# A change to a kernel

A Trainium2 kernel in raw Bass. Each change is traced through the code before it is run; then its result is given, and at the end why.

## The inputs

The reference program's inputs, by name, type and shape:

~~~text
L0_attn_x: float32 [16, 256, 128]
L0_attn_W1: float32 [128, 128]
L0_attn_b1: float32 [128]
L0_attn_W2: float32 [128, 128]
L0_attn_b2: float32 [128]
L0_attn_Wg: float32 [3072, 128]
L0_attn_bg: float32 [3072]
L0_attn_Wo: float32 [128, 1024]
L0_attn_bo: float32 [128]
L0_ffn_keys: float32 [16, 128]
L0_ffn_w1: float32 [16, 512, 128]
L0_ffn_b1: float32 [16, 512]
L0_ffn_w2: float32 [16, 128, 512]
L0_ffn_b2: float32 [16, 128]
L0_ffn_rw: float32 [16, 128]
L0_ffn_rb: float32 [16]
L1_attn_Wq: float32 [128, 128]
L1_attn_Wk: float32 [128, 128]
L1_attn_Wv: float32 [128, 128]
L1_attn_Wo: float32 [128, 128]
L1_attn_bo: float32 [128]
L1_attn_Aq: float32 [16, 128]
L1_attn_Bq: float32 [128, 16]
L1_attn_Ak: float32 [16, 128]
L1_attn_Bk: float32 [128, 16]
L1_attn_Av: float32 [16, 128]
L1_attn_Bv: float32 [128, 16]
L1_attn_Ao: float32 [16, 128]
L1_attn_Bo: float32 [128, 16]
L1_ffn_wf: float32 [128, 128]
L1_ffn_uf: float32 [128, 128]
L1_ffn_bf: float32 [128]
L1_ffn_wi: float32 [128, 128]
L1_ffn_ui: float32 [128, 128]
L1_ffn_bi: float32 [128]
L1_ffn_wc: float32 [128, 128]
L1_ffn_uc: float32 [128, 128]
L1_ffn_bc: float32 [128]
L1_ffn_wo: float32 [128, 128]
L1_ffn_uo: float32 [128, 128]
L1_ffn_bo: float32 [128]
L1_ffn_in_c: float32 [128]
~~~

## The kernel

This version passes the check below. Parts that the changes do not touch are left out, as marked.

~~~python
import concourse.bass as bass
from concourse import mybir
from contextlib import ExitStack
DT = mybir.dt
fp32, bf16, i32, u32 = DT.float32, DT.bfloat16, DT.int32, DT.uint32
ACT = mybir.ActivationFunctionType
ALU = mybir.AluOpType
B, N, D = 16, 256, 128
TOK = B * N
TT = N // 128
H, DH = 16, 64
PAIRS = H // 2
WINDOW = 64
SCALE0 = DH ** -0.5
E, TOPK, F = 16, 4, 512
FC = F // 128
H1, DH1 = 16, 8
SCALE1 = DH1 ** -0.5
RANK, LORA = 16, 1.0 / 16
NPART = 3
MROW = 64
NMAX = NPART * H // 2
BIG = 1.0e30
EPS = 1e-5
GT = 128
# ... lines 26 to 32 stand in the diff
WCOLS = WA + WB
def batch_loop(eng, front, end, back, body):
    for b in range(front):
        body(b)
    with eng.Fori(front, end) as b:
        body(b)
    for b in range(end, end + back):
        body(b)
# ... lines 41 to 44 left out
    def before(self, b, k=0):
# ... lines 46 to 74 left out
def build(nc, t, out):
    ctx = ExitStack()
    with ctx:
        def sb(name, shape, dt=fp32, c=ctx):
            return c.enter_context(nc.sbuf_tensor(name, shape, dt))
        def sem(name):
            return ctx.enter_context(nc.semaphore(name))
        psum = ctx.enter_context(nc.psum_tensor("psum", [128, 8 * 512], fp32))
        bank = [psum[:, i * 512:(i + 1) * 512] for i in range(8)]
        ident = sb("ident", [128, 128])
        x_all = sb("x_all", [128, B * TT, D])
        wall = sb("wall", [128, E, WCOLS])
        posf_all = sb("posf_all", [128, B * TT * TOPK])
        pos_all = sb("pos_all", [128, B * TT * TOPK], u32)
        gate_all = sb("gate_all", [128, B, TT * TOPK])
        count = sb("count", [128, E])
        first_row = sb("first_row", [128, E])
# ... lines 92 to 94 left out
        delta = sb("delta", [128, E])
# ... lines 96 to 165 left out
        cw = sb("cw", [128, 4, D])
        cwqk = sb("cwqk", [128, 2, D])
        lora_a = sb("lora_a", [RANK, 4, D])
        lora_b = sb("lora_b", [RANK, 4, D])
        gw = sb("gw", [128, 4, D])
        gu = sb("gu", [128, 4, D])
        gcol = sb("gcol", [128, 4])
        bo1 = sb("bo1", [128, D])
        bo2 = sb("bo2", [128, D])
        identb = sb("identb", [128, 128], bf16)
# ... lines 176 to 180 left out
        shift = qst[0][:, :, :].rearrange("q h n -> q (h n)").bitcast(fp32).rearrange("q (n e) -> q n e", e=E)
# ... lines 182 to 184 left out
        c2 = sb("c2", [128, N])
        e2 = ExitStack()
        xg = sb("xg", [128, 4, D], c=e2)
        xgT = sb("xgT", [128, 4, GT], c=e2)
        wA = sb("wA", [128, 4, WA], c=e2)
        wB = sb("wB", [128, 4, WB], c=e2)
# ... lines 191 to 199 stand in the diff
        x2T = sb("x2T", [128, 3, N])
        parts = sb("parts", [128, NPART, 2 * N], bf16)
        rest = sb("rest", [128, 2 * N])
# ... lines 203 to 223 left out
        UP = [psum[:, 0:1024], psum[:, 1024:2048]]
# ... lines 225 to 227 left out
        ys = nc.dram_tensor("ys", (NT * GT, D), fp32, kind="Internal").ap()
# ... lines 229 to 231 left out
        names = """w_in xT_in0 xT_in1 xT_in2 xT_in3 wg_in rest_in x_in wall_in cst cst2 went_on hA_mm hA_act hB_mm h_ready
            qk_mm q_ev k_ev v_mm v_ev hv_ready
            scores shifted_ready exps rinv_ready pn_ready pn1_ready pt_mm ptA_ev ptB_ev pv_mm ot_ev wo_mm yT_ev
            m_y var_ready pow_ready x1c_ready m_x x1T_ready m_l mask_ready m_r pos_ready xsq_ready x1_kept scat exp_w top_ready
            ksq_ready rmat_ready a_done plan_ready zrow_ready plan_out plan_in pad_in
# ... lines 237 to 243 stand in the diff
        def is_pair(b, p, off):
            return 0 <= 8 * b + p + off < 8 * B if isinstance(b, int) else True
        def is_batch(b, off):
            return 0 <= b + off < B if isinstance(b, int) else True
        def need(eng, name, n):
            if not isinstance(n, int) or n > 0:
                eng.wait_ge(s[name], n)
        def need_alone(eng, name, n):
            if not isinstance(n, int) or n > 0:
                eng.wait_ge(s[name], n)
                eng.sem_inc(s["went_on"], 1)
# ... lines 255 to 259 left out
        def has(b, off):
            return 0 <= b + off < B if isinstance(b, int) else True
# ... lines 262 to 268 left out
        OB, TO, MIS = bank[5][:, 0:N], bank[5][:, N:2 * N], [bank[6], bank[7]]
# ... lines 270 to 274 left out
            need(eng, f"free{use[0]}", tally[use[0]].before(b, use[1] + done))
        def need_x2T_x3T(eng, b):
            need(eng, f"free{TX[0]}", tally[TX[0]].before(b))
# ... lines 278 to 284 stand in the diff
        block = ctx.enter_context(nc.Block())
        NCH = TOK // 512
        @block.sync
        def _(sp):
            def load(dst, src, signal):
                dst = dst[:, :, :] if len(dst.shape) == 3 else dst[:, :]
                sp.dma_start(dst, t[src]).then_inc(s[signal], 16)
            for dst, src in ((w1, "w1T"), (w2, "w2T"), (cols, "colsA")):
                load(dst, src, "w_in")
            for c in range(4):
                sp.dma_start(hT[:, c * (TOK // 4):(c + 1) * (TOK // 4)], t["xT"][:, c * (TOK // 4):(c + 1) * (TOK // 4)]).then_inc(s[f"xT_in{c}"], 16)
            load(wg, "wgT", "wg_in")
            for dst, src in ((ident, "ident"), (bv, "bvB"), (keysT, "keysT"), (rwT, "rwT"), (rconst, "rbB"), (wo, "woT")):
# ... lines 298 to 303 stand in the diff
            sp.wait_ge(s["plan_ready"], 1)
            sp.dma_start(plan_d, plan2[:, :, :].rearrange("q k c -> q (k c)")).then_inc(s["plan_out"], 16)
            sp.wait_ge(s["zrow_ready"], 1)
            for e in range(3):
                pad(sp, e)
            sp.wait_ge(s["plan_out"], 16)
            sp.dma_start(plan[:, :], plan_d.rearrange("(o t) c -> o (t c)", o=1)).then_inc(s["plan_in"], 16)
            for e in range(3, E // 2):
                pad(sp, e)
            sp.wait_ge(s["plan_in"], 16)
            sp.wait_ge(s["pad_in"], 16 * (E + 1))
            sp.wait_ge(s["a_done"], 4)
            def row_of(n):
                at = 2 * n + 1
                src = plan[0:1, at:at + 1] if isinstance(n, int) else plan[0:1, bass.ds(at, 1)]
                return sp.value_load(src, min_val=0, max_val=DUMMY)
            def load_rows(n, buf):
                need_alone(sp, "tin_mm", n - 3)
                sp.dma_start(xg[:, buf, :], xs[bass.ds(row_of(n), GT), :]).then_inc(s[f"xg_in{buf}"], 16)
            def store_rows(n, buf):
                need_alone(sp, "yrow_ready", n + 2)
                need_alone(sp, "ys_out", 8 * n)
                sp.dma_start(ys[bass.ds(n * GT, 2 * GT), :].rearrange("(a p) d -> p a d", a=2), yrow[:, buf:buf + 2, :]).then_inc(s["ys_out"], 16)
# ... lines 327 to 343 stand in the diff
                    spread_maxima(b, TMB, par, 1)
                if has(b, 2):
                    load = (par + 2) % 3
                    need_alone(sp, "parts_ready", b + 3)
                    need_alone(sp, "stk", 16 * NSTK * (b + 2))
                    for w in range(2):
                        sp.dma_start(qkd[w].rearrange("a r n -> r a n"), parts[:, :, w * N:(w + 1) * N]).then_inc(s["qkd_out"], 16)
# ... lines 351 to 354 left out
                    for qa in range(NPART):
                        count = NPART - qa
                        sp.dma_start(kst[load][DH1 * n:DH1 * (n + count), :, :], rows[1, 0:DH1 * count, :, :]).then_inc(s["stk"], 16)
                        for k in range(count):
                            sp.dma_start(qst[load][DH1 * (n + k):DH1 * (n + k + 1), :, :], rows[0, DH1 * qa:DH1 * (qa + 1), :, :]).then_inc(s["stk"], 16)
                        n += count
                    sp.dma_start(qst[load][MROW:MROW + NMAX, :, :], no_maxima).then_inc(s["stk"], 16)
                if has(b, 1):
                    spread_maxima(b, TMA, (par + 1) % 3, 0)
            def spread_maxima(b, use, slot, half):
                need_alone(sp, f"free{use[0]}", tally[use[0]].before(b, use[1] + 1))
                hh = H1 // 2
                sp.dma_start(qst[slot][MROW:MROW + NMAX, half * hh:half * hh + hh, :],
                             mrow[:, half, :].rearrange("q (o n) -> q o n", o=1).to_broadcast([NMAX, hh, N])).then_inc(s["mrow_in"], 16)
            no_maxima = zeros.bitcast(bf16).rearrange("(q h) n -> q h n", h=H1)
            sp.wait_ge(s["zeros_out"], 16 * NMAX * H1 // 128)
            sp.wait_ge(s["cleared"], 2)
            attention_loop(sp, attention)
            for c in range(B // 4):
                sp.wait_ge(s["fin_ready"], c + 1)
                sp.dma_start(out[c * 4 * N:(c + 1) * 4 * N, :].rearrange("(n p) d -> p n d", p=128), x_all[:, 8 * c:8 * c + 8, :]).then_inc(s["out_done"], 16)
            sp.wait_ge(s["out_done"], 16 * B // 4)
        @block.gpsimd
        def _(pool):
# ... lines 379 to 394 left out
            g.memset(count[:, :], 0.0).then_inc(s["cst"], 1)
# ... lines 396 to 402 left out
            def body(b):
                for p in range(8):
                    if p == 5 and is_batch(b, 1):
                        need(pool, "v_mm", 4 * b + 4)
                        g.tensor_copy(hV[:, :], hT[:, bass.ds((b + 1) * N, N)]).then_inc(s["hv_ready"], 1)
# ... lines 408 to 410 left out
                    if p == 5 and is_batch(b, -1):
                        need(pool, "x1c_ready", b)
                        g.tensor_copy(x_all[:, bass.ds((b - 1) * TT, TT), :], x1c[:, :, :]).then_inc(s["x1_kept"], 1)
                    if p < 4 and is_batch(b, -2):
                        if p == 0:
                            need_alone(pool, "pos_ready", b - 1)
                        for k in (2 * p, 2 * p + 1):
                            nc.gpsimd.indirect_dma_start(
                                out=xs, out_offset=bass.IndirectOffsetOnAxis(pos[:, k:k + 1], 0),
                                in_=x1c[:, k // TOPK, :], in_offset=None).then_inc(s["scat"], 16)
                    if is_pair(b, p, 0):
                        par = p % 2
                        for h in range(2):
                            need_alone(pool, "rinv_ready", 2 * pair(b, p) + (h + 1))
                            for it in range(TT - h):
                                n = 2 * h + it
                                x = P[:, par, it, h, 0:(N - WINDOW if it == 0 else N)]
                                g.tensor_scalar(x, x, rinv[:, par, n:n + 1], None, ALU.mult).then_inc(s["pn_ready"], 1)
            batch_loop(pool, 2, B - 1, 3, body)
            pool.wait_ge(s["scat"], 16 * B * TT * TOPK)
# ... lines 431 to 436 left out
            def select_rows():
                rows = kst[0][MROW:MROW + NMAX, :, :]
                g.drain()
                for half in range(2):
                    r = rows[:, half * H1 // 2:(half + 1) * H1 // 2, :]
                    for k in range(NPART):
                        g.affine_select(out=r, in_=r, compare_op=ALU.not_equal, fill=1.0, base=-k * H1 // 2,
                                        pattern=[[-1, H1 // 2], [0, N]], channel_multiplier=1)
                        g.drain()
            def select_copy(k):
                g.drain()
# ... lines 448 to 457 stand in the diff
                g.drain()
                w //= 2
            g.tensor_tensor(at, at, shift[:, :, 0:1], ALU.add)
            g.drain()
            g.tensor_copy(pos_all[:, :], posf_all[:, :])
# ... lines 463 to 470 left out
            g.memset(v32[:, :, :, :, DH1:DH1 + 1], 1.0).then_inc(s["cleared"], 1)
            pool.wait_ge(s["wB_ready"], NT)
            clear(2)
# ... lines 474 to 502 stand in the diff
                    g.tensor_copy(x_all[:, bass.ds((b - 1) * TT, TT), :], x3c[:, :, :]).then_inc(s["x3_kept"], 1)
                if has(b, 3):
# ... lines 505 to 513 stand in the diff
            def new_state(b):
                if has(b, -2):
                    need_alone(pool, "gate_act", b - 1)
                    g.tensor_scalar(tf[:, :], tf[:, :], 1.0, 0.5, ALU.add, ALU.mult)
                    g.tensor_scalar(ti[:, :], ti[:, :], 1.0, None, ALU.add)
                    g.drain()
                    g.tensor_tensor(c2[:, :], c2[:, :], tf[:, :], ALU.mult)
                    g.tensor_tensor(tg[:, :], tg[:, :], ti[:, :], ALU.mult)
# ... lines 522 to 540 stand in the diff
            g.tensor_tensor(xo, xo, per_batch(state), ALU.add).then_inc(s["h_pre_last"], 1)
            for c in range(GROUPS):
                if c == 1:
                    pool.wait_ge(s["h_act"], GROUPS)
                    g.tensor_tensor(xt, xt, xo, ALU.add).then_inc(s["last_sum"], 1)
                pool.wait_ge(s["var3_ready"], c + 1)
                g.tensor_tensor(rstd2[:, c, :], ve2[:, c, :], minus_half[:, :], ALU.pow).then_inc(s["pow3_ready"], 1)
        @block.tensor
        def _(pe):
            mm = nc.tensor.matmul
            pe.wait_ge(s["w_in"], 48)
            def qk(b, p, n):
# ... lines 553 to 558 left out
                mm(J[:, N:2 * N], wg[:, H * DH + r * 128:H * DH + (r + 1) * 128], tok, start=True, stop=True).then_inc(s["qk_mm"], 1)
            def vproj(nv, half, jt):
                need(pe, "v_ev", nv)
                c0 = 2 * H * DH + half * 512
                mm(M[:, :], hV[:, jt * 128:(jt + 1) * 128], wg[:, c0:c0 + 512], start=True, stop=True).then_inc(s["v_mm"], 1)
            for c in range(NCH + 1):
                if c < NCH:
# ... lines 566 to 569 left out
                    mm(bank[c % 2][:, :], w1[:, :], hT[:, c * 512:(c + 1) * 512], start=True, stop=True).then_inc(s["hA_mm"], 1)
                if c >= 1:
# ... lines 572 to 574 left out
                    mm(bank[2 + c % 2][:, :], w2[:, :], h1[:, (c - 1) % 2, :], start=True, stop=True).then_inc(s["hB_mm"], 1)
# ... lines 576 to 582 left out
            mm(M[:, 0:E], ones[:, :], ksq[:, :], start=True, stop=True).then_inc(s["ksq_ready"], 1)
# ... lines 584 to 588 left out
            def body(b):
                for p in range(8):
                    par, par1 = p % 2, (p - 1) % 2
# ... lines 592 to 655 left out
            def after_attention(b, p):
# ... lines 657 to 671 left out
                if p == 7:
# ... lines 673 to 677 left out
                    mm(M[:, E:2 * E], onesb[:, :], mask[:, 0, :], start=False, stop=True)
                    mm(M[:, 2 * E:3 * E], onesb[:, :], mask[:, 0, :], start=True, stop=False)
                    mm(M[:, 2 * E:3 * E], onesb[:, :], mask[:, 1, :], start=False, stop=True).then_inc(s["m_r"], 1)
            batch_loop(pe, 2, B - 1, 2, body)
            pe.wait_ge(s["wall_in"], 16)
# ... lines 683 to 688 stand in the diff
                need(pe, f"xg_in{buf}", loads)
# ... lines 690 to 716 stand in the diff
                        need(pe, "wB_ready", n - 1)
                        need(pe, "yrow_ready", n - 3)
# ... lines 719 to 725 stand in the diff
                nxt = (par + 1) % 3
                for p in range(8):
                    if has(b, 0):
# ... lines 729 to 736 left out
                    off, j = quad(b, p)
                    if p % 2 == 0 and has(b, off):
# ... lines 739 to 742 left out
                        for jt in range(TT):
                            for r in range(4):
                                hd = 4 * j + r
                                last = mm(OB[32 * r:32 * r + 32, 0:N], v32[:, vpar, jt, hd, :], pc[:, hd // 2 % 4, r % 2, jt, :],
                                          start=(jt == 0), stop=(jt == TT - 1))
                        last.then_inc(s["pv_full"], 1)
                    if p == 4 and has(b, -2):
# ... lines 750 to 755 stand in the diff
                    if p % 2 == 1 and has(b, off):
                        need(pe, "o_free", 4 * b + (p - 1) // 2)
                        for it in range(TT):
                            last = nc.tensor.transpose(TO[:, it * 128:(it + 1) * 128], oTc[:, it * 128:(it + 1) * 128], ident[:, :])
# ... lines 760 to 762 left out
                    if p == 1 and has(b, 2):
                        need_free(pe, b, QK)
                        need_x2T_x3T(pe, b)
                        mm(shared(QK)[:, 0:N], cwqk[:, 0, :], x2T[:, (par + 2) % 3, :], start=True, stop=True)
                        mm(shared(QK)[:, N:2 * N], cwqk[:, 1, :], x2T[:, (par + 2) % 3, :], start=True, stop=True).then_inc(s[f"full{QK[0]}"], 1)
                    if p == 2 and has(b, -1):
                        need_free(pe, b, TOT)
                        need(pe, "to_free", 4 * b)
# ... lines 771 to 777 stand in the diff
                        last.then_inc(s[f"full{VP[0]}"], 1)
                    if p == 3 and has(b, -1):
                        need_free(pe, b, WO)
# ... lines 781 to 824 left out
            pe.wait_ge(s["scan_done"], B + 1)
            for it in range(TT):
                last = mm(SB[0][:, it * D:(it + 1) * D], c2[:, it * 128:(it + 1) * 128], gu[:, 3, :], start=True, stop=True)
            last.then_inc(s["state_mm"], 1)
        @block.scalar
        def _(act):
            sc = nc.scalar
            act.wait_ge(s["w_in"], 48)
            def qk_evac(b, p, n):
                r = (p + 7) % 8
                need(act, "qk_mm", n + 1)
                sc.activation(qT[:, r, :], J[:, 0:N], ACT.Identity, bias=cols[:, 3 + r:4 + r]).then_inc(s["q_ev"], 1)
                sc.activation(kT[:, r, :], J[:, N:2 * N], ACT.Identity, bias=cols[:, 3 + PAIRS + r:4 + PAIRS + r]).then_inc(s["k_ev"], 1)
            for c in range(NCH + 1):
                if c < NCH:
# ... lines 840 to 842 left out
                    sc.activation(h1[:, c % 2, :], bank[c % 2][:, :], ACT.Silu, bias=cols[:, 0:1]).then_inc(s["hA_act"], 1)
                if c >= 1:
                    act.wait_ge(s["hB_mm"], c)
                    sc.activation(hT[:, (c - 1) * 512:c * 512], bank[2 + c % 2][:, :], ACT.Identity, bias=cols[:, 1:2]).then_inc(s["h_ready"], 1)
# ... lines 847 to 850 left out
            def body(b):
                for p in range(8):
                    par, par1 = p % 2, (p - 1) % 2
# ... lines 854 to 858 left out
                    if is_pair(b, p, -2):
                        need(act, "pt_mm", 2 * pair(b, p, -1))
                        need(act, "pv_mm", pair(b, p, -3))
                        sc.activation(PT[:, par, 1, WINDOW:2 * N], PTB[:, WINDOW:2 * N], ACT.Copy).then_inc(s["ptB_ev"], 1)
                    if is_pair(b, p, -1):
                        need(act, "rinv_ready", 2 * pair(b, p))
                        x = P[:, par1, 1, 1, :]
                        sc.activation(x, x, ACT.Identity, scale=rinv[:, par1, 3:4]).then_inc(s["pn1_ready"], 1)
                    if p == 5 and is_batch(b, -1):
                        need(act, "m_x", b)
                        sc.activation(x1T[:, :], M[:, 0:N], ACT.Copy).then_inc(s["x1T_ready"], 1)
                    if is_pair(b, p, 0):
                        need(act, "pt_mm", 2 * pair(b, p) - 2 if not isinstance(b, int) or 8 * b + p > 1 else 0)
                        for h in range(2):
                            for it in range(TT):
# ... lines 874 to 876 left out
                                last = sc.activation(P[:, par, it, h, 0:w], shifted[:, par, it, h, 0:w], ACT.Exp, scale=-1.0,
                                                     bias=least[:, par, n:n + 1], accum_out=rowsum[:, par, n:n + 1])
# ... lines 879 to 881 left out
                    if p == 5 and is_batch(b, -1):
                        for it in range(TT):
                            sc.activation(sqj[:, :], x1c[:, it, :], ACT.Square, accum_out=xsq[:, it:it + 1]).then_inc(s["xsq_ready"], 1)
                            need(act, "xsq_ready", 2 * b - 1 + it)
                    if p == 2 and is_batch(b, -1):
                        need(act, "wo_mm", 8 * b)
                        need(act, "m_y", b - 1)
                        sc.activation(yT[:, :], Y[:, 0:N], ACT.Identity, bias=cols[:, 2:3]).then_inc(s["yT_ev"], 1)
            batch_loop(act, 2, B - 1, 2, body)
            for k in range(0, E, 4):
                act.wait_ge(s["b2_mm"], k + 4)
                sc.copy(wall[:, k:k + 4, WA + FC * D:WCOLS], psum[:, k * D:(k + 4) * D].rearrange("q (e d) -> q e d", e=4))
            act.drain().then_inc(s["a_done"], 1)
            act.wait_ge(s["plan_ready"], 1)
            act.wait_ge(s["zrow_ready"], 1)
            for e in range(E // 2, E + 1):
# ... lines 898 to 912 stand in the diff
                    if has(b, 0):
                        need(act, "st_full", 8 * b + p + 1)
                        need(act, "pv_full", 4 * b + (p // 2 - 1))
                        sc.activation(pc[:, p % 4, :, :, :].rearrange("q h j n -> q (h j n)"), ST, ACT.Exp, scale=SCALE1).then_inc(s["exps1"], 1)
                    if p % 2 == 0 and has(b, off):
                        need(act, "pv_full", 4 * b + p // 2)
                        need(act, "to_full", 4 * b + (p // 2 - 1))
                        sc.activation(oTc[:, :], OB, ACT.Copy).then_inc(s["o_free"], 1)
# ... lines 921 to 927 stand in the diff
                        last.then_inc(s[f"free{VP[0]}"], 1)
                    if p == 1 and has(b, 0):
                        maxima_row(b, TMB, 1)
                    if p == 1 and has(b, 2):
                        need_full(act, b, QK)
                        need(act, "qkd_out", 32 * (b + 2))
                        sc.activation(parts[:, 0, :], shared(QK)[:, :], ACT.Copy).then_inc(s["a1_ready"], 1)
                    if p == 4 and has(b, -2):
# ... lines 936 to 947 stand in the diff
                            last = sc.activation(x2T[:, par, :], shared(TX)[:, 0:N], ACT.Copy)
# ... lines 949 to 957 stand in the diff
                    act.wait_ge(s["h_pre"], c + 1)
                else:
                    act.wait_ge(s["h_pre_last"], 1)
                sc.activation(xo_all[:, 8 * c:8 * c + 8, :], xo_all[:, 8 * c:8 * c + 8, :], ACT.Tanh).then_inc(s["h_act"], 1)
            for c in range(GROUPS):
                act.wait_ge(s["scale_ready"], c + 1)
# ... lines 964 to 966 left out
                last.then_inc(s["fin_ready"], 1)
        @block.vector
        def _(dve):
# ... lines 970 to 975 left out
            v.tensor_scalar(first_row[:, :], first_row[:, :], 16.0, None, ALU.mult).then_inc(s["rmat_ready"], 1)
# ... lines 977 to 986 left out
            def body(b):
                for p in range(8):
                    par, par1 = p % 2, (p - 1) % 2
                    if is_pair(b, p, -2):
                        need(dve, "pv_mm", pair(b, p, -3))
                        need(dve, "pt_mm", 2 * pair(b, p, -2) + 1)
                        v.tensor_copy(PT[:, par, 0, WINDOW:2 * N], PTA[:, WINDOW:2 * N]).then_inc(s["ptA_ev"], 1)
# ... lines 994 to 997 left out
                    if is_pair(b, p, 0):
                        for h, bk in ((0, S0), (1, S1)):
                            need_alone(dve, "scores", 2 * pair(b, p) + (h + 1))
                            for it in range(TT):
# ... lines 1002 to 1004 left out
                                v.tensor_tensor_reduce(out=shifted[:, par, it, h, 0:w], in0=bk[:, c0:c0 + w],
                                                       in1=band[:, it, 0:w], scale=-SCALE0, scalar=3.0e38, op0=ALU.add, op1=ALU.min,
                                                       accum_out=least[:, par, n:n + 1]).then_inc(s["shifted_ready"], 1)
# ... lines 1008 to 1065 left out
                    if p == 7:
# ... lines 1067 to 1078 left out
                        v.tensor_copy(pos[:, :], posf[:, :]).then_inc(s["pos_ready"], 1)
# ... lines 1080 to 1116 left out
            v.drain().then_inc(s["plan_ready"], 1)
            v.tensor_tensor(past[:, :], ncum[:, :], ntile[:, :], ALU.subtract)
            v.drain()
            v.scalar_tensor_tensor(past[:, :], past[:, :], float(GT), first_row[:, :], ALU.mult, ALU.subtract)
# ... lines 1121 to 1128 stand in the diff
                return dve.value_load(src, min_val=0, max_val=E - 1)
            def weights_A(e, par):
                v.tensor_copy(wA[:, par, :], wall[:, bass.ds(e, 1), 0:WA].rearrange("q o c -> q (o c)")).then_inc(s["wA_ready"], 1)
            def weights_B(e, par):
                v.tensor_copy(wB[:, par, :], wall[:, bass.ds(e, 1), WA:WCOLS].rearrange("q o c -> q (o c)")).then_inc(s["wB_ready"], 1)
            def rows_T(n, buf):
                need(dve, "tin_mm", n + 1)
                v.tensor_copy(xgT[:, buf, :], TI[buf % 2][:, 0:GT]).then_inc(s["xgT_ready"], 1)
            for n in range(2):
                first = expert_of(n)
# ... lines 1139 to 1167 stand in the diff
                        weights_A(e, q)
                        need(dve, "up_mm", 4 * n - 4)
                        rows_T(n + 2, q)
# ... lines 1171 to 1184 stand in the diff
                for h in (2 * p, 2 * p + 1):
                    need(dve, "s_full", H1 * (b + 1) + (h + 1))
                    v.tensor_reduce(out=mx[:, :, h], in_=SB[(par + 1 + h) % 3].rearrange("q (i n) -> q i n", i=TT),
                                    axis=mybir.AxisListType.X, op=ALU.max).then_inc(s["max_done"], 1)
# ... lines 1189 to 1199 left out
            def norm_tiles(b):
                first = 0 if has(b, 3) else TT
                outs = [x2c[:, it, :] for it in range(TT)] if has(b, 3) else []
                return sums[:, first:, :], outs + ([x3c[:, it, :] for it in range(TT)] if has(b, -1) else [])
            def norms_start(b):
                if has(b, 3):
                    need(dve, "comb_done", b + 4)
                if has(b, -1):
                    need_full(dve, b, WO)
                    need(dve, "x2_kept", b)
                    v.tensor_tensor(res2, shared(WO)[:, 0:N].rearrange("q (i d) -> q i d", i=TT), x_all[:, bass.ds((b - 1) * TT, TT), :], ALU.add).then_inc(s[f"free{WO[0]}"], 1)
# ... lines 1211 to 1213 left out
                moments(v, x, n, st2, mv2[:, 0], nh2[:, 0, 0:n], ve2[:, 0, 0:n]).then_inc(s["var2_ready"], 1)
# ... lines 1215 to 1230 left out
            def attention(b, par):
                for p in range(8):
# ... lines 1233 to 1236 left out
                    off, j = quad(b, p)
                    if p % 2 == 1 and has(b, off):
                        need(dve, "to_full", 4 * b + (p - 1) // 2)
                        o = TO.rearrange("q (i r c) -> q i r c", i=TT, r=4)
                        v.reciprocal(dinv[:, :, :], o[:, :, :, DH1])
                        v.drain()
                        for it in range(TT):
# ... lines 1244 to 1261 stand in the diff
            v.tensor_tensor(state[:, :, :], SB[0][:, 0:N].rearrange("q (i d) -> q i d", i=TT), bo2[:, :].rearrange("q (o d) -> q o d", o=1).to_broadcast([128, TT, D]), ALU.add)
            v.drain().then_inc(s["state_ready"], 1)
            for c in range(GROUPS - 1):
                xo, xt = group(c)
                v.tensor_tensor(xo, xo, per_batch(state), ALU.add).then_inc(s["h_pre"], 1)
            def squared(c):
                x, h = x_all[:, 8 * c:8 * c + 8, :], xo_all[:, 8 * c:8 * c + 8, :]
                if c < GROUPS - 1:
                    dve.wait_ge(s["h_act"], c + 1)
                    v.tensor_tensor(x, x, h, ALU.add)
                    v.drain()
                else:
                    dve.wait_ge(s["last_sum"], 1)
                moments(v, x, 8, st2, mv2[:, c], nh2[:, c, :], ve2[:, c, :]).then_inc(s["var3_ready"], 1)
            def scales(c):
                dve.wait_ge(s["pow3_ready"], c + 1)
                refine(v, rstd2[:, c, :], nh2[:, c, :], u2[:, :])
                v.scalar_tensor_tensor(shift2[:, c, :], mv2[:, c, :, 0], -1.0, rstd2[:, c, :], ALU.mult, ALU.mult).then_inc(s["scale_ready"], 1)
            dve.wait_ge(s["x3_kept"], B + 1)
# ... lines 1281 to 1296 left out
    for dst, src in (("w1T", "attn_W1"), ("w2T", "attn_W2"), ("wgT", "attn_Wg"), ("keysT", "ffn_keys"), ("rwT", "ffn_rw")):
# ... lines 1298 to 1331 left out
~~~

## The check

Each version is built for the chip and then run in the instruction-level simulator with its race detector on. The run must end, and the outputs must be finite and agree with the reference within bounds. A version can fail by a data race, a semaphore race, a deadlock, NaN or inf, wrong values, a read of memory that it has not written, or a refusal by the build. The simulator fills memory that was never written with NaN and refuses most reads of bytes that still belong to an earlier tile. The race detector takes semaphore waits and drains, with what follows from them, as order. Queue order serves between TensorE's matmuls and transposes, except in the row-tile case below; on another engine it does not order a compute instruction's write after an earlier compute instruction's read, whatever the distance. It also counts as data races, when nothing orders them, two engines on one PSUM bank and 32-partition quadrant, reads included; two matmuls from different row tiles of one tiling mode into one bank and quadrant; and two Pool instructions in which different Q7 cores both read or both write the same 16 partitions, the cores being counted from each operand's start partition. A wait on an engine's compute instruction covers its earlier compute instructions. Most reads of SBUF or PSUM bytes last written under another tensor's name are refused, padding included.

## Change 1, to the kernel above

~~~diff
--- before.py
+++ after.py
@@ -26,7 +26,8 @@
 CAP = TOK + GT
 DUMMY = E * CAP
 NT = (TOK * TOPK + E * (GT - 1)) // GT
-NT += -NT % 4
+TURN = 8
+NT += -NT % TURN
 ROWS = DUMMY + GT
 WA = F + FC
 WB = FC * D + D
@@ -191,9 +192,9 @@
         hid = sb("hid", [128, 4, FC, GT], c=e2)
         yrow = sb("yrow", [128, 4, D], c=e2)
         e2.close()
-        yk = sb("yk", [128, TT * TOPK, D])
+        yk = sb("yk", [128, 3, TT * TOPK, D])
         posc = sb("posc", [128, TT * TOPK], u32)
-        gcur = sb("gcur", [128, TT * TOPK])
+        gcur = sb("gcur", [128, 3, TT * TOPK])
         sums = sb("sums", [128, 2 * TT, D])
         acc, res2 = sums[:, 0:TT, :], sums[:, TT:2 * TT, :]
         x2c = sb("x2c", [128, TT, D])
@@ -237,7 +238,7 @@
             b2_mm xg_in0 xg_in1 xg_in2 xg_in3 tin_mm xgT_ready wA_ready wB_ready up_mm hid_ready dn_mm yrow_ready ys_out
             cw_in lora_mm c_set cleared mrow_in to_full to_free st_full exps1 s_full max_done pv_full o_free full0 full1 free0 free1 a1_ready parts_ready
             qkd_out stk zeros_out nm_ready x2_ready x2_kept x3_ready x3_kept gate_act scan_done
-            yk_in comb_done var2_ready pow2_ready posc_ready state_mm state_ready h_pre h_pre_last last_sum var3_ready pow3_ready scale_ready h_act fin_ready out_done""".split()
+            yk_in0 yk_in1 gates_in weighed comb_done var2_ready pow2_ready posc_ready state_mm state_ready h_pre h_pre_last last_sum var3_ready pow3_ready scale_ready h_act fin_ready out_done""".split()
         s = {n: sem(n) for n in names}
         def pair(b, p, off=0):
             return 8 * b + (p + off)
@@ -278,7 +279,7 @@
         def quad(b, p):
             return (-1, 3) if p < 2 else (0, p // 2 - 1)
         def is_tile(i, p, off):
-            return 0 <= 4 * i + p + off < NT if isinstance(i, int) else True
+            return 0 <= TURN * i + p + off < NT if isinstance(i, int) else True
         def pad(eng, e):
             at = eng.value_load(pad_at[0:1, e:e + 1], min_val=0, max_val=DUMMY) if e < E else DUMMY
             eng.dma_start(xs[bass.ds(at, GT), :], zrow[:, :]).then_inc(s["pad_in"], 16)
@@ -298,6 +299,9 @@
                 load(dst, src, "rest_in")
             sp.dma_start(x_all[:, :, :], t["x"].rearrange("(n p) d -> p n d", p=128)).then_inc(s["x_in"], 16)
             load(wall[:, :, 0:WA + FC * D + 1], "wall", "wall_in")
+            sp.wait_ge(s["wo_mm"], PAIRS * B)
+            for dst, src in ((cw, "cw"), (lora_a, "lora_a"), (lora_b, "lora_b"), (gw, "gw"), (gu, "gu"), (gcol, "gcol"), (bo1, "bo1"), (bo2, "bo2")):
+                load(dst, src, "cw_in")
             sp.wait_ge(s["zrow_ready"], 1)
             for k in range(0, NMAX * H1, 128):
                 sp.dma_start(zeros[k:k + 128, :], zrow[:, :]).then_inc(s["zeros_out"], 16)
@@ -327,17 +331,13 @@
             for n in range(4):
                 load_rows(n, n)
             def body(i):
-                for p in range(4):
-                    n = 4 * i + p
+                for p in range(TURN):
+                    n = TURN * i + p
                     if is_tile(i, p, 4):
-                        load_rows(n + 4, p)
+                        load_rows(n + 4, p % 4)
                     if p % 2 == 1 and is_tile(i, p, -5):
                         store_rows(n - 5, (p - 5) % 4)
-                if isinstance(i, int) and i == 0:
-                    for dst, src in ((cw, "cw"), (lora_a, "lora_a"), (lora_b, "lora_b"), (gw, "gw"), (gu, "gu"), (gcol, "gcol"),
-                                     (bo1, "bo1"), (bo2, "bo2")):
-                        load(dst, src, "cw_in")
-            batch_loop(sp, 2, NT // 4 - 1, 2, body)
+            batch_loop(sp, 2, NT // TURN - 1, 2, body)
             sp.wait_ge(s["ys_out"], 8 * NT)
             def attention(b, par):
                 if has(b, 0):
@@ -448,10 +448,11 @@
                 g.tensor_copy(kst[k][MROW:MROW + NMAX, :, :].rearrange("q h n -> q (h n)").bitcast(fp32),
                               kst[0][MROW:MROW + NMAX, :, :].rearrange("q h n -> q (h n)").bitcast(fp32))
             npos = B * TT * TOPK
-            pool.wait_ge(s["plan_ready"], 3)
+            pool.wait_ge(s["plan_ready"], 2)
+            for e in range(E):
+                g.tensor_scalar(shift[:, :, e], posf_all[:, :], first_row[:, e:e + 1], delta[:, e:e + 1], ALU.is_ge, ALU.mult)
+            g.drain()
             at = posf_all[:, :].rearrange("q (n o) -> q n o", o=1)
-            g.tensor_tensor(shift[:, :, :], shift[:, :, :], delta[:, :].rearrange("q (o e) -> q o e", o=1).to_broadcast([128, npos, E]), ALU.mult)
-            g.drain()
             w = E // 2
             while w:
                 g.tensor_tensor(shift[:, :, 0:w], shift[:, :, 0:w], shift[:, :, w:2 * w], ALU.add)
@@ -474,29 +475,23 @@
             select_copy(2)
             g.drain().then_inc(s["cleared"], 1)
             pool.wait_ge(s["ys_out"], 8 * NT)
-            def fetch(b):
-                if has(b, 4):
-                    g.tensor_copy(posc[:, :], pos_all[:, bass.ds((b + 4) * TT * TOPK, TT * TOPK)]).then_inc(s["posc_ready"], 1)
-                    need_alone(pool, "posc_ready", b + 5)
-                    need_alone(pool, "comb_done", b + 4)
-                    for n in range(TT * TOPK):
-                        g.indirect_dma_start(out=yk[:, n, :], out_offset=None, in_=ys,
-                                             in_offset=bass.IndirectOffsetOnAxis(posc[:, n:n + 1], 0)).then_inc(s["yk_in"], 16)
+            def fetch(b, par, half):
+                if has(b, 5):
+                    slot, count = (par + 2) % 3, TT * TOPK // 2
+                    if half == 0:
+                        need_alone(pool, "comb_done", b + 3)
+                        g.tensor_copy(gcur[:, slot, :], gate_all[:, bass.ds(b + 5, 1), :].rearrange("q o k -> q (o k)")).then_inc(s["gates_in"], 1)
+                        g.tensor_copy(posc[:, :], pos_all[:, bass.ds((b + 5) * TT * TOPK, TT * TOPK)]).then_inc(s["posc_ready"], 1)
+                        need_alone(pool, "posc_ready", b + 6)
+                    need_alone(pool, f"yk_in{half}", 16 * count * (b + 5))
+                    for n in range(count * half, count * half + count):
+                        g.indirect_dma_start(out=yk[:, slot, n, :], out_offset=None, in_=ys,
+                                             in_offset=bass.IndirectOffsetOnAxis(posc[:, n:n + 1], 0)).then_inc(s[f"yk_in{half}"], 16)
             def deviations(b):
                 if has(b, 3) or has(b, -1):
                     n = TT * (has(b, 3) + has(b, -1))
                     need_alone(pool, "var2_ready", b + 4)
                     g.tensor_tensor(rstd2[:, 0, 0:n], ve2[:, 0, 0:n], minus_half[:, 0:n], ALU.pow).then_inc(s["pow2_ready"], 1)
-            def weigh(b):
-                if has(b, 4):
-                    need(pool, "yk_in", 16 * TT * TOPK * (b + 5))
-                    g.tensor_copy(gcur[:, :], gate_all[:, bass.ds(b + 4, 1), :].rearrange("q o k -> q (o k)"))
-                    g.drain()
-                    g.tensor_tensor(yk[:, :, :], yk[:, :, :], gcur[:, :].rearrange("q (n o) -> q n o", o=1).to_broadcast([128, TT * TOPK, D]), ALU.mult)
-                    g.drain()
-                    y4 = yk[:, :, :].rearrange("q (i k) d -> q i k d", i=TT)
-                    g.tensor_tensor(y4[:, :, 0:2, :], y4[:, :, 0:2, :], y4[:, :, 2:4, :], ALU.add)
-                    g.drain()
             def keep(b):
                 if has(b, -1):
                     need(pool, "x3_ready", b)
@@ -505,9 +500,12 @@
                     need_alone(pool, "x2_ready", b + 4)
                     g.tensor_tensor(x_all[:, bass.ds((b + 3) * TT, TT), :], x2c[:, :, :],
                                     bo1[:, :].rearrange("q (o d) -> q o d", o=1).to_broadcast([128, TT, D]), ALU.add).then_inc(s["x2_kept"], 1)
-            def combine(b):
+            def combine(b, par):
                 if has(b, 4):
-                    y4 = yk[:, :, :].rearrange("q (i k) d -> q i k d", i=TT)
+                    need_alone(pool, "weighed", 2 * (b + 5))
+                    y4 = yk[:, (par + 1) % 3, :, :].rearrange("q (i k) d -> q i k d", i=TT)
+                    g.tensor_tensor(y4[:, :, 0:2, :], y4[:, :, 0:2, :], y4[:, :, 2:4, :], ALU.add)
+                    g.drain()
                     g.tensor_tensor(acc, y4[:, :, 0, :], y4[:, :, 1, :], ALU.add)
                     g.drain()
                     g.tensor_tensor(acc, acc, x_all[:, bass.ds((b + 4) * TT, TT), :], ALU.add).then_inc(s["comb_done"], 1)
@@ -522,19 +520,19 @@
                     g.drain()
                     g.tensor_tensor(c2[:, :], c2[:, :], tg[:, :], ALU.add).then_inc(s["scan_done"], 1)
             def outputs(b, par):
-                fetch(b)
                 deviations(b)
-                weigh(b)
+                fetch(b, par, 0)
                 keep(b)
-                combine(b)
+                combine(b, par)
                 new_state(b)
+                fetch(b, par, 1)
             pool.sem_inc(s["x3_kept"], 1)
-            for b in range(-4, 3):
+            for b in range(-5, 2):
                 outputs(b, b % 3)
             with pool.Fori(0, 3) as i:
                 for k in range(3):
-                    outputs(3 * i + (3 + k), k)
-            for b in range(B - 4, B + 2):
+                    outputs(3 * i + (2 + k), (2 + k) % 3)
+            for b in range(B - 5, B + 2):
                 outputs(b, b % 3)
             xo, xt = group(GROUPS - 1)
             pool.wait_ge(s["state_ready"], 1)
@@ -683,6 +681,11 @@
             for e in range(E):
                 b2 = wall[:, e, WA + FC * D:WA + FC * D + 1].to_broadcast([128, D])
                 mm(psum[:, e * D:(e + 1) * D], b2, ident[:, :], start=True, stop=True).then_inc(s["b2_mm"], 1)
+            pe.wait_ge(s["cw_in"], 128)
+            pe.wait_ge(s["pos_ready"], B)
+            for k in range(4):
+                last = mm(MIS[1][:, k * D:(k + 1) * D], lora_a[:, k, :], lora_b[:, k, :], start=True, stop=True)
+            last.then_inc(s["lora_mm"], 1)
             pe.drain().then_inc(s["a_done"], 1)
             pe.wait_ge(s["a_done"], 4)
             def rows_in(n, buf, loads):
@@ -690,27 +693,20 @@
                 need(pe, "xgT_ready", n - 1)
                 nc.tensor.transpose(TI[buf % 2][:, 0:GT], xg[:, buf, :], ident[:, :]).then_inc(s["tin_mm"], 1)
             rows_in(0, 0, 16)
+            pe.wait_ge(s["c_set"], 1)
             rows_in(1, 1, 16)
             def tiles(i):
-                if isinstance(i, int) and i == 1:
-                    pe.wait_ge(s["cw_in"], 128)
-                    pe.wait_ge(s["xgT_ready"], 6)
-                    for k in range(4):
-                        last = mm(MIS[1][:, k * D:(k + 1) * D], lora_a[:, k, :], lora_b[:, k, :], start=True, stop=True)
-                    last.then_inc(s["lora_mm"], 1)
-                for p in range(4):
-                    n, two = 4 * i + p, p % 2
+                for p in range(TURN):
+                    n, two = TURN * i + p, p % 2
                     if is_tile(i, p, 0):
                         need(pe, "xgT_ready", n + 1)
                         need(pe, "wA_ready", n + 1)
                         need(pe, "hid_ready", 4 * n - 4)
                         for f in range(FC):
                             at = (f // 2) * 512 + (f % 2) * GT
-                            mm(UP[two][:, at:at + GT], wA[:, p, f * 128:(f + 1) * 128], xgT[:, p, :], start=True, stop=True).then_inc(s["up_mm"], 1)
-                    if isinstance(i, int) and i == 1 and p == 1:
-                        pe.wait_ge(s["c_set"], 1)
+                            mm(UP[two][:, at:at + GT], wA[:, p % 4, f * 128:(f + 1) * 128], xgT[:, p % 4, :], start=True, stop=True).then_inc(s["up_mm"], 1)
                     if is_tile(i, p, 2):
-                        rows_in(n + 2, (p + 2) % 4, 16 * (i + (p + 2) // 4) + 16)
+                        rows_in(n + 2, (p + 2) % 4, 16 * (i * (TURN // 4) + (p + 2) // 4) + 16)
                     if is_tile(i, p, -2):
                         m = (p - 2) % 4
                         need(pe, "hid_ready", 4 * n - 4)
@@ -719,7 +715,7 @@
                         for f in range(FC):
                             last = mm(DN[two][:, 0:D], hid[:, m, f, :], wB[:, m, f * D:(f + 1) * D], start=(f == 0), stop=(f == FC - 1))
                         last.then_inc(s["dn_mm"], 1)
-            batch_loop(pe, 2, NT // 4 - 1, 2, tiles)
+            batch_loop(pe, 2, NT // TURN - 1, 2, tiles)
             pe.wait_ge(s["c_set"], 1)
             pe.wait_ge(s["cleared"], 2)
             def attention(b, par):
@@ -750,6 +746,7 @@
                         need(pe, "scan_done", b - 1)
                         need_x2T_x3T(pe, b)
                         gates(b, GA)
+                    if p == 6 and has(b, -2):
                         gates(b, GB)
                     if p == 5 and has(b, 1):
                         maxima_T(b, TMA, 0, 2 * b + 3)
@@ -771,7 +768,7 @@
                         for it in range(TT):
                             last = nc.tensor.transpose(shared(TOT)[:, it * 128:(it + 1) * 128], otok[:, it, :], ident[:, :])
                         last.then_inc(s[f"full{TOT[0]}"], 1)
-                    if p == 2 and has(b, 1):
+                    if p == 3 and has(b, 1):
                         need_free(pe, b, VP)
                         for jt in range(TT):
                             last = mm(shared(VP)[:, jt * D:(jt + 1) * D], x2T[:, nxt, jt * 128:(jt + 1) * 128], cw[:, 2, :], start=True, stop=True)
@@ -898,15 +895,15 @@
                 pad(act, e)
             act.wait_ge(s["a_done"], 4)
             def tiles(i):
-                for p in range(4):
-                    n, two = 4 * i + p, p % 2
+                for p in range(TURN):
+                    n, two = TURN * i + p, p % 2
                     if is_tile(i, p, 0):
                         need(act, "dn_mm", n - 3)
                         for f in range(FC):
                             at = (f // 2) * 512 + (f % 2) * GT
                             need(act, "up_mm", 4 * n + (2 * (f // 2) + 2))
-                            sc.activation(hid[:, p, f, :], UP[two][:, at:at + GT], ACT.Gelu, bias=wA[:, p, F + f:F + f + 1]).then_inc(s["hid_ready"], 1)
-            batch_loop(act, 2, NT // 4 - 1, 2, tiles)
+                            sc.activation(hid[:, p % 4, f, :], UP[two][:, at:at + GT], ACT.Gelu, bias=wA[:, p % 4, F + f:F + f + 1]).then_inc(s["hid_ready"], 1)
+            batch_loop(act, 2, NT // TURN - 1, 2, tiles)
             def attention(b, par):
                 for p in range(8):
                     off, j = quad(b, p)
@@ -921,7 +918,7 @@
                     if p == 2 and has(b, -1):
                         need_full(act, b, TOT)
                         sc.activation(oT[:, :], shared(TOT)[:, 0:N], ACT.Copy).then_inc(s[f"free{TOT[0]}"], 1)
-                    if p == 2 and has(b, 1):
+                    if p == 3 and has(b, 1):
                         need_full(act, b, VP)
                         for jt in range(TT):
                             last = sc.activation(v32[:, (par + 1) % 3, jt, :, 0:DH1], shared(VP)[:, jt * D:(jt + 1) * D].rearrange("q (h d) -> q h d", h=H1), ACT.Copy)
@@ -936,12 +933,15 @@
                         need_full(act, b, GA)
                         sc.activation(tf[:, :], shared(GA)[:, 0:N], ACT.Tanh, bias=gcol[:, 0:1], scale=0.5)
                         sc.activation(ti[:, :], shared(GA)[:, N:2 * N], ACT.Tanh, bias=gcol[:, 1:2], scale=0.5).then_inc(s[f"free{GA[0]}"], 1)
-                    if p == 4 and has(b, -2):
+                    if p == 6 and has(b, -2):
                         need_full(act, b, GB)
                         sc.activation(tg[:, :], shared(GB)[:, 0:N], ACT.Tanh, bias=gcol[:, 2:3]).then_inc(s["gate_act"], 1)
                         sc.activation(xo_all[:, bass.ds((b - 2) * TT, TT), :].rearrange("q i d -> q (i d)"), shared(GB)[:, N:2 * N], ACT.Copy).then_inc(s[f"free{GB[0]}"], 1)
                     if p == 5 and has(b, 1):
                         maxima_row(b, TMA, 0)
+                    if p in (5, 6) and has(b, 3) and has(b, 4):
+                        if not (isinstance(b, int) and b == -3):
+                            weigh(b, par, p - 5)
                     if p == 7 and (has(b, 3) or has(b, -1)):
                         need_full(act, b, TX)
                         if has(b, 3):
@@ -949,9 +949,21 @@
                         if has(b, -1):
                             last = sc.activation(x3T[:, :], shared(TX)[:, N:2 * N], ACT.Copy)
                         last.then_inc(s[f"free{TX[0]}"], 1)
+                    if p == 7 and isinstance(b, int) and b == -3:
+                        for half in range(2):
+                            weigh(b, par, half)
+            def weigh(b, par, half):
+                slot, count = (par + 1) % 3, TT * TOPK // 2
+                need(act, f"yk_in{half}", 16 * count * (b + 5))
+                need(act, "gates_in", b + 5)
+                for n in range(count * half, count * half + count):
+                    last = sc.activation(yk[:, slot, n, :], yk[:, slot, n, :], ACT.Identity, scale=gcur[:, slot, n:n + 1])
+                last.then_inc(s["weighed"], 1)
             def maxima_row(b, use, half):
                 need_full(act, b, use)
                 sc.activation(mrow[:, half, :], shared(use).bitcast(bf16)[0:NMAX, 0:N], ACT.Copy).then_inc(s[f"free{use[0]}"], 1)
+            for half in range(2):
+                weigh(-4, -4 % 3, half)
             attention_loop(act, attention)
             for c in range(GROUPS):
                 if c < GROUPS - 1:
@@ -1121,8 +1133,20 @@
             v.drain()
             v.tensor_copy(delta[:, 0:1], past[:, 0:1])
             v.tensor_tensor(delta[:, 1:E], past[:, 1:E], past[:, 0:E - 1], ALU.subtract).then_inc(s["plan_ready"], 1)
+            dve.wait_ge(s["lora_mm"], 1)
+            for k in range(2):
+                v.scalar_tensor_tensor(cwqk[:, k, :].rearrange("q (d h) -> q h d", h=H1), MIS[1][:, k * D:(k + 1) * D].rearrange("q (h d) -> q h d", h=H1), LORA,
+                                       cw[:, k, :].rearrange("q (h d) -> q h d", h=H1), ALU.mult, ALU.add)
+            v.scalar_tensor_tensor(cw[:, 2:4, :], MIS[1][:, 2 * D:4 * D].rearrange("q (k d) -> q k d", k=2), LORA, cw[:, 2:4, :], ALU.mult, ALU.add)
+            v.drain().then_inc(s["c_set"], 1)
             dve.wait_ge(s["wall_in"], 16)
             dve.wait_ge(s["a_done"], 4)
+            v.tensor_copy(identb[:, :], ident[:, :])
+            v.tensor_scalar(gu[:, :, :], gu[:, :, :], 0.5, None, ALU.mult)
+            v.tensor_scalar(gcol[:, 0:2], gcol[:, 0:2], 0.5, None, ALU.mult)
+            v.memset(c2[:, :], 0.0)
+            v.drain()
+            v.tensor_scalar(c2[:, :], c2[:, :], gcol[:, 3:4], 2.0, ALU.add, ALU.mult).then_inc(s["scan_done"], 1)
             dve.wait_ge(s["plan_in"], 16)
             def expert_of(n):
                 src = plan[0:1, 2 * n:2 * n + 1] if isinstance(n, int) else plan[0:1, bass.ds(2 * n, 1)]
@@ -1139,29 +1163,9 @@
                 weights_A(first, n)
                 rows_T(n, n)
                 weights_B(first, n)
-            def add_lora():
-                dve.wait_ge(s["cw_in"], 128)
-                dve.wait_ge(s["lora_mm"], 1)
-                for k in range(2):
-                    v.scalar_tensor_tensor(cwqk[:, k, :].rearrange("q (d h) -> q h d", h=H1), MIS[1][:, k * D:(k + 1) * D].rearrange("q (h d) -> q h d", h=H1), LORA,
-                                           cw[:, k, :].rearrange("q (h d) -> q h d", h=H1), ALU.mult, ALU.add)
-                v.scalar_tensor_tensor(cw[:, 2:4, :], MIS[1][:, 2 * D:4 * D].rearrange("q (k d) -> q k d", k=2), LORA, cw[:, 2:4, :], ALU.mult, ALU.add)
-                v.drain().then_inc(s["c_set"], 1)
-            def prepare():
-                v.tensor_copy(identb[:, :], ident[:, :])
-                v.tensor_scalar(gu[:, :, :], gu[:, :, :], 0.5, None, ALU.mult)
-                v.tensor_scalar(gcol[:, 0:2], gcol[:, 0:2], 0.5, None, ALU.mult)
-                v.memset(c2[:, :], 0.0)
-                v.drain()
-                v.tensor_scalar(c2[:, :], c2[:, :], gcol[:, 3:4], 2.0, ALU.add, ALU.mult).then_inc(s["scan_done"], 1)
-                npos = B * TT * TOPK
-                v.tensor_tensor(shift[:, :, :], posf_all[:, :].rearrange("q (n o) -> q n o", o=1).to_broadcast([128, npos, E]),
-                                first_row[:, :].rearrange("q (o e) -> q o e", o=1).to_broadcast([128, npos, E]), ALU.is_ge).then_inc(s["plan_ready"], 1)
             def tiles(i):
-                for p in range(4):
-                    n, q = 4 * i + p, (p + 2) % 4
-                    if isinstance(i, int) and i == 1 and p == 0:
-                        add_lora()
+                for p in range(TURN):
+                    n, q = TURN * i + p, (p + 2) % 4
                     if is_tile(i, p, 2):
                         e = expert_of(n + 2)
                         need(dve, "hid_ready", 4 * n - 4)
@@ -1171,14 +1175,12 @@
                     if is_tile(i, p, -2):
                         m = (p - 2) % 4
                         need(dve, "dn_mm", n - 1)
-                        need(dve, "ys_out", 16 * ((n - 4) // 2) if isinstance(n, int) else 32 * i + (16 * ((p - 4) // 2)))
+                        need(dve, "ys_out", 16 * ((n - 4) // 2) if isinstance(n, int) else 8 * TURN * i + (16 * ((p - 4) // 2)))
                         v.tensor_tensor(yrow[:, m, :], DN[p % 2][:, 0:D], wB[:, m, FC * D:FC * D + D], ALU.add).then_inc(s["yrow_ready"], 1)
                     if is_tile(i, p, 2):
                         need(dve, "yrow_ready", n - 1)
                         weights_B(e, q)
-                if isinstance(i, int) and i == 1:
-                    prepare()
-            batch_loop(dve, 2, NT // 4 - 1, 2, tiles)
+            batch_loop(dve, 2, NT // TURN - 1, 2, tiles)
             def row_maxima(b, p, par):
                 if not has(b, 1):
                     return
@@ -1244,18 +1246,18 @@
                             last = v.tensor_tensor(otok[:, it, 32 * j:32 * j + 32].rearrange("q (r c) -> q r c", r=4), o[:, it, :, 0:DH1],
                                                    dinv[:, it, :].rearrange("q (r o) -> q r o", o=1).to_broadcast([128, 4, DH1]), ALU.mult)
                         v.drain().then_inc(s["to_free"], 1)
-                    if p == 3 and (has(b, 3) or has(b, -1)):
+                    if p == 4 and (has(b, 3) or has(b, -1)):
                         norms_start(b)
-                    if p == 4 and (has(b, 3) or has(b, -1)):
+                    if p == 6 and (has(b, 3) or has(b, -1)):
                         norms_end(b)
-                    row_maxima(b, p, par)
-                    if p == 1 and has(b, 2):
+                    if p == 2 and has(b, 2):
                         need(dve, "a1_ready", b + 3)
                         v.tensor_tensor(rest[:, :], shared(QK)[:, :], parts[:, 0, :], ALU.subtract).then_inc(s[f"free{QK[0]}"], 1)
                         v.drain()
                         v.tensor_copy(parts[:, 1, :], rest[:, :])
                         v.drain()
                         v.tensor_tensor(parts[:, 2, :], rest[:, :], parts[:, 1, :], ALU.subtract).then_inc(s["parts_ready"], 1)
+                    row_maxima(b, p, par)
             attention_loop(dve, attention)
             dve.wait_ge(s["state_mm"], 1)
             need(dve, f"free{GB[0]}", tally[GB[0]].before(B + 2))
~~~

### Trace

**Step 1. Hunks.**
- TURN = 8: NT rounding; `is_tile`, the sp/pe/act/dve tile loops, `hid`, `wA`, `xgT` indices `p % 4`.
- `yk` and `gcur` gain a slot dimension of 3; `posc` stays `[128, TT * TOPK]`.
- Semaphores: `yk_in` becomes `yk_in0`/`yk_in1`; `gates_in` and `weighed` are new.
- The `cw` loads move behind `wo_mm`; the LoRA matmuls into `MIS[1]` (bank 7) and the DVE additions move ahead of the tiles.
- `shift` is built on Pool by `tensor_scalar`; its `plan_ready` wait falls to 2.
- Pool: `fetch` runs one batch earlier, in halves; `weigh` goes to ACT; loop ranges -5..1, 2..10, 11..17.
- Attention: `gates(b, GB)` to p 6, VP to p 3, norms to p 4 and p 6, QK split to p 2 on DVE.

**Step 2. Tile arithmetic.** NT = (16384 + 2032) // 128 = 143, rounded to 144 by either 4 or 8. NT // TURN = 18; front 0..1, Fori 2..16, back 17..18. In body 18, `is_tile(18, p, -2)` admits p = 0, 1, giving m = 142, 143. `is_tile(18, p, -5)` with p = 1, 3 stores 140 and 142 in pairs. The xg count for tile n+2 is 16*(2i + (p+2)//4) + 16: i = 2, p = 6 names tile 24, the seventh load of slot 0, and 16*(4+2)+16 = 112 agrees. The ys_out register form is 64i + 16*((p-4)//2), equal to 16*((n-4)//2). These counts are right.

**Step 3. Does every use of `cw` follow its load and scaling?** Eight loads give `cw_in` 128; PE has `pe.wait_ge(s["cw_in"], 128)` before the LoRA matmuls, and DVE waits `lora_mm`, so it inherits the loads for `cw`, `gu` and `gcol`. `MIS[1]` is next written by `rows_in(1, 1, 16)`, behind `pe.wait_ge(s["c_set"], 1)`. DVE's `c_set` precedes its `a_done` wait, and PE's `a_done` does not need `c_set`, so no cycle shows. Which phase-A buffers lie under `cw`, and who else uses bank 7 then, stands in left-out lines.

**Step 4. `shift`.** `plan_ready` increments are the drain, then `delta`; two in all, with the former third removed. Pool waits 2, which covers both `delta` writes and `first_row`. The `tensor_scalar` takes two fp32 `[128, 1]` scalars, `is_ge` then `mult`: the old product. A `g.drain()` precedes the halving sum. Legal and ordered; the former owner of those bytes is not printed.

**Step 5. Is the set of weighed batches complete?** ACT calls `weigh(-4)` ahead of the loop, `weigh(-3)` at p 7, and for b = -2..11 at p 5 and 6 (`has(b,3) and has(b,4)`). That is 16 batches, 32 increments. `combine(b)` needs 2*(b+5): b = -4 needs 2, b = 11 needs 32. `yk_in{half}` wants 64*(b+5), and fetches through b-1 supply 64*(b+5). `gates_in` b+5 also agrees. Slots: fetch at b uses (b+2)%3 for batch b+5; weigh and combine at b+1 use (b+2)%3. They agree.

**Step 6. Can the new waits form a ring?** ACT's `weigh(b)` at p 5 needs `fetch(b-1, .., 1)`, which follows `combine(b-1)` and `new_state(b-1)`. Those need `weighed` from iteration b-1 and `gate_act` b-2, raised at p 6 of iteration b-1. For b = -3 the weighing stands after the TX copies, and `comb_done` 1 comes from `weigh(-4)`, issued before the loop. No ring appears. Moving GB past TMA could upset a shared bank's tally, but the bank assignments are left out.

**Step 7. Is a `yk` or `gcur` slot overwritten while in use?** At b the slot last held batch b+2. `need_alone(pool, "comb_done", b + 3)` covers batches 0..b+2, and combine follows `weighed`. At b = 0 that is three combines, batches 0, 1, 2; the slot held batch 2. Closed by that line. `acc` is rewritten in `combine(b)` only after `keep(b)` has waited `x2_ready` b + 4, after the norms.

**Step 8. Is `posc` free when it is rewritten?** It has one slot. The removed code kept it safe through `need(pool, "yk_in", 16 * TT * TOPK * (b + 5))` in Pool's `weigh`, which made Pool see all eight gathers finish before the next `fetch`. That wait is now on ACT.

Trip b = -5: `posc` gets batch 0, `posc_ready` 1 is awaited, and four gathers with `posc[:, n:n + 1]`, n = 0..3, are issued on `yk_in0`. `deviations`, `keep`, `combine` and `new_state` have no active branch at -5. Half 1 then waits `yk_in1` 0, which is skipped, and issues gathers n = 4..7 reading `posc[:, 4:8]`.

Trip b = -4: `deviations(-4)` is inactive, since -4+3 < 0. In `fetch(-4, .., 0)`, `comb_done` -1 is skipped. `gcur` slot 1 is copied, and then `g.tensor_copy(posc[:, :], pos_all[...])` writes all eight columns. The `yk_in0` wait for 64 stands after this write, and the `yk_in1` wait for 64 stands later still, in half 1. No drain or wait on the gathers lies between the reads and the write.

**Step 9. Could something else order it?** The wait for `posc_ready` orders the copy before the new gathers, not old gathers before the copy. `went_on` is a sequencer increment. Queue order on Pool does not order this write after the earlier read under the check. If the gather's indices are read by the Q7 cores at descriptor generation, the read is still a Pool access with no completion seen. The Trainium skill's GPSIMD engine page says consecutive Pool instructions are no barrier between cores, and its DMA page makes the completion semaphore the ordering an author has.

Middle trip b = 3: fetch(2, half 1) reads `posc` for batch 7. `deviations(3)` waits `var2_ready` 7, which comes from norms on batch 6, needing `comb_done` 7, batches 0..6. That chain covers the gathers of batch 6 and earlier, not batch 7's. `comb_done` 6 covers still less. ACT waits for batch 7's gathers at p 5 and 6 of iteration 3, after the norms start at p 4. So the exposure recurs each trip. At b = 10, the last fetch, batch 14's gathers stand against the write for batch 15.

The finding: the reads of `posc[:, 4:8]` and the following rewrite are unordered. If the write won, batch 0's later gathers would take batch 1's rows.

**Step 10. Remaining places.** VP stays behind TOT and ahead of WO in PE order, with ACT and PE moved alike. `parts_ready` keeps its increments. The ACT `scale=gcur[:, slot, n:n + 1]` is a legal per-partition scalar. ACT's in-place weighing is a single instruction per column block. `yk` covers expert-phase bytes only after `ys_out` 8*NT; its growth of 8 KiB lies over the roughly 33 KiB that `e2` frees.

**Step 11. Weighing.** The one fault followed to an end in printed lines is the lost wait between the gathers and the rewrite of `posc`, met first at b = -4, before any output exists. Counts, slots and wait cycles otherwise agree. The remaining doubt is whether the detector accounts the index read as finished at issue. The forecast is a data race on `posc`.

Verdict before the run: it fails with a data race (chance of passing: 33 in 100).

### Result

The version failed with a data race.

~~~text
RaceCondition: Single-core race (core 0)
WRITE(posc) without proper synchronization with prior op READ(posc) that updates yk_in0 to 16, but this WRITE only waited on yk_in0 >= 0.
Prior Instruction I-1791 :  PL DMACopy out=[dt.float32@yk_set:[[3072, 128], [1, 128]]] in=[dt.float32@ys_set:[[128, 18432], [1, 128]], dt.uint32@posc_set:[[8, 128], [1, 1]], R[Pool_last_index_1789]] queue=qPoolDynamic mode=Copy oob_is_err=True cce_op=AluOpType.bypass single_packet=False ant_dge_precooked=False  update:S[yk_in0]+=16
Current Instruction I-1814 :  PL TensorCopy out=[dt.uint32@posc_set:[[8, 128], [1, 8]]] in=[dt.uint32@pos_all_set+8:[[128, 128], [1, 8]]]  update:S[posc_ready]++1
~~~

## Trying a fix

Step 8 found this fault: the message's WRITE(posc), a TensorCopy of eight columns, had waited on `yk_in0` >= 0 only, against the gather's read that brings it to 16. A repair that keeps the copy of all eight columns must await both halves' gathers before it. Moving the existing waits does so without extra buffers.

~~~diff
--- before.py
+++ after.py
@@ -481,8 +481,9 @@
                     if half == 0:
                         need_alone(pool, "comb_done", b + 3)
+                        for k in range(2):
+                            need_alone(pool, f"yk_in{k}", 16 * count * (b + 5))
                         g.tensor_copy(gcur[:, slot, :], gate_all[:, bass.ds(b + 5, 1), :].rearrange("q o k -> q (o k)")).then_inc(s["gates_in"], 1)
                         g.tensor_copy(posc[:, :], pos_all[:, bass.ds((b + 5) * TT * TOPK, TT * TOPK)]).then_inc(s["posc_ready"], 1)
                         need_alone(pool, "posc_ready", b + 6)
-                    need_alone(pool, f"yk_in{half}", 16 * count * (b + 5))
                     for n in range(count * half, count * half + count):
                         g.indirect_dma_start(out=yk[:, slot, n, :], out_offset=None, in_=ys,
~~~

Trip b = -4 now awaits 64 on `yk_in0` and `yk_in1` before rewriting `posc`; later trips await 64 * (b + 5), all that earlier fetches supply. The gathers depend on no later work, so no ring arises. Each semaphore's wait still precedes its next increments, and the number of `went_on` increments is unchanged. The remaining risk is a second fault in the moved attention steps or a left-out line, which the early stop could have hidden. Chance of passing: 77 in 100.

The patched version passed the check.

The run bears out the cause for the checker; the patched version was not run on a chip. The patch cures the fault: both halves' gathers complete before all of `posc` is rewritten. It gives up overlap, since half 0's gathers and the `gcur` copy now also stand behind the previous half 1's gathers. Copying and guarding each half of `posc` separately would be another place to mend it. The other hunks passed only together.

## Why change 1 failed

The deciding rule comes from the message, with the check: Pool queue order does not order a compute instruction's write after an earlier compute instruction's or gather's read. Before the change, Pool's own `weigh` waited for `yk_in` to reach 128 * (b + 5) each trip, ahead of the next copy into `posc`.

On a chip: the skill pages say Pool instructions are no barrier between Q7 cores and that a pair of them builds the descriptors, so no order is given. Harm is possible, not run.

The trace in hindsight. Steps 8 and 9 decided it and reached the real cause. Step 9 is right that the reads of "`posc[:, 4:8]`" are unordered, but too narrow in its finding and in "batch 0's later gathers" for the first refill: the message names a gather on `yk_in0`, from half 0, and at that refill all eight reads were unordered. Step 2 "giving m = 142, 143" is false: `m = (p - 2) % 4` gives 2 and 3; the tiles are 142 and 143. Step 10 "roughly 33 KiB" is 32,832 bytes, about 32.1 KiB. Step 6 is false in that `weigh(b)` "at p 5" needs half 1 of `fetch(b-1)`: `weigh(b, par, p - 5)` takes half 0 at p 5, which waits on `yk_in0` from the half fetched ahead of `combine(b-1)`, and half 1 at p 6; its conclusion that no ring appears is not harmed. Step 3's claim that `rows_in(1, 1, 16)` next writes `MIS[1]` rests on the unprinted `TI`. Step 11's doubt is settled for the checker: the index read counts until `yk_in0` or `yk_in1` reports the gather complete. The patched version's pass bears out, for the checker, the closings on shared banks, waits and slots.

To carry over. When a wait for gathers moves to another engine, check that each refill of their index buffer is still ordered after the completion of every gather that reads the refilled bytes, for example by the refilling engine's own wait or by a chain of waits that leads to it, from the first refill on.
